# A change to a kernel

A Trainium2 kernel in raw Bass. Each change is traced through the code before it is run; then its result is given, and at the end why.

## The inputs

From the reference program:

~~~python
kernel_name = 'mk_gnn_ffn_d4_gnn_r16_22e692'
~~~

The reference program's inputs, by name, type and shape:

~~~text
x: float32 [3125, 256]
src: int32 [50000]
dst: int32 [50000]
edge_attr_256: float32 [50000, 256]
L0_gnn_W: float32 [256, 8, 32]
L0_gnn_att_src: float32 [8, 32]
L0_gnn_att_dst: float32 [8, 32]
L0_gnn_bias: float32 [256]
L0_ffn_gate_w: float32 [256, 16]
L0_ffn_gate_b: float32 [16]
L0_ffn_w1: float32 [16, 256, 512]
L0_ffn_b1: float32 [16, 512]
L0_ffn_w2: float32 [16, 512, 256]
L0_ffn_b2: float32 [16, 256]
L0_ffn_gamma: float32 [256]
L0_ffn_beta: float32 [256]
L1_gnn_W: float32 [8, 256, 32]
L1_gnn_a_src: float32 [8, 32]
L1_gnn_a_dst: float32 [8, 32]
L1_ffn_Wr: float32 [256, 8]
L1_ffn_br: float32 [8]
L1_ffn_W1: float32 [8, 256, 512]
L1_ffn_b1: float32 [8, 512]
L1_ffn_W2: float32 [8, 512, 256]
L1_ffn_b2: float32 [8, 256]
L1_ffn_gamma: float32 [256]
L1_ffn_beta: float32 [256]
L2_gnn_W1: float32 [256, 8, 32]
L2_gnn_a_src1: float32 [8, 32]
L2_gnn_a_dst1: float32 [8, 32]
L2_gnn_b1: float32 [256]
L2_gnn_W2: float32 [256, 1, 256]
L2_gnn_a_src2: float32 [1, 256]
L2_gnn_a_dst2: float32 [1, 256]
L2_gnn_b2: float32 [256]
L2_ffn_W_gat: float32 [256, 16]
L2_ffn_att_src: float32 [4, 4]
L2_ffn_att_dst: float32 [4, 4]
L2_ffn_b_gat: float32 [16]
L2_ffn_ln_gamma: float32 [16]
L2_ffn_ln_beta: float32 [16]
L2_ffn_W1: float32 [4, 256, 512]
L2_ffn_b1: float32 [4, 512]
L2_ffn_W2: float32 [4, 512, 256]
L2_ffn_b2: float32 [4, 256]
L2_ffn_edge_index: int32 [2, 65536]
L3_gnn_Wq: float32 [256, 256]
L3_gnn_bq: float32 [256]
L3_gnn_Wk: float32 [256, 256]
L3_gnn_bk: float32 [256]
L3_gnn_Wv: float32 [256, 256]
L3_gnn_bv: float32 [256]
L3_gnn_We: float32 [256, 256]
L3_gnn_Ws: float32 [256, 256]
L3_gnn_bs: float32 [256]
L3_ffn_Wr: float32 [256, 8]
L3_ffn_br: float32 [8]
L3_ffn_W1: float32 [8, 256, 256]
L3_ffn_b1: float32 [8, 256]
L3_ffn_g1: float32 [8, 256]
L3_ffn_be1: float32 [8, 256]
L3_ffn_m1: float32 [8, 256]
L3_ffn_v1: float32 [8, 256]
L3_ffn_W2: float32 [8, 256, 256]
L3_ffn_b2: float32 [8, 256]
L3_ffn_g2: float32 [8, 256]
L3_ffn_be2: float32 [8, 256]
L3_ffn_m2: float32 [8, 256]
L3_ffn_v2: float32 [8, 256]
L3_ffn_Wo: float32 [8, 256, 256]
L3_ffn_bo: float32 [8, 256]
~~~

## The kernel

This version passes the check below. Parts that the changes do not touch are left out, as marked.

~~~python
import math
from contextlib import ExitStack
import numpy as np
import concourse.bass as bass
from concourse import mybir
F32 = mybir.dt.float32
BF16 = mybir.dt.bfloat16
I32 = mybir.dt.int32
U32 = mybir.dt.uint32
ALU = mybir.AluOpType
ACT = mybir.ActivationFunctionType
AX = mybir.AxisListType
P = 128
N_NODES = 3125
D = 256
DC = D // P
NT = -(-N_NODES // P)
NPAD = NT * P
LAST = N_NODES - (NT - 1) * P
N_EDGES = 50000
HEADS = 8
C = D // HEADS
ROW = D + HEADS
STEPS = (N_EDGES + NT * (P - 1)) // P + 1
BATCH = 8
SLOTS = 4
# ... lines 27 to 37 left out
NEG = -1.0e30
UN = 5
assert NT % UN == 0
CK = 16
NCK = STEPS // CK
GR = 4
MOE_E = 16
MOE_R = 4
PIECES = 3
MOE_T = (2 * NPAD + MOE_E * (P - 1)) // P
HC = C + 1
HW = HEADS * HC
RW = HW + HEADS
# ... lines 51 to 60 left out
    def sb(self, name, shape, dt=F32):
        return self.stack.enter_context(self.nc.sbuf_tensor(f"{self.name}_{name}", shape, dt))
    def psum(self, name, shape, dt=F32):
        return self.stack.enter_context(self.nc.psum_tensor(f"{self.name}_{name}", shape, dt))
    def sem(self, name):
        return self.stack.enter_context(self.nc.semaphore(f"{self.name}_{name}"))
class Chain:
    def __init__(self, eng, sem):
        self.eng, self.sem, self.n = eng, sem, 0
# ... lines 70 to 84 left out
def over_partitions(ap, n=P):
    return ap.partition_broadcast(n)
def load_constants(nc, K):
    with Phase(nc, "const") as ph:
        ident_zero, ident_set, iota_set = ph.sem("ident_zero"), ph.sem("ident_set"), ph.sem("iota_set")
# ... lines 90 to 112 left out
def edge_schedule(nc, K, x_in, src, dst):
    G4 = 4
    KP = STEPS // G4
# ... lines 116 to 118 left out
    with Phase(nc, "sched") as ph:
# ... lines 120 to 141 left out
        part = ph.sb("part", [KP, G4, NT])
# ... lines 143 to 150 left out
        rows = ph.sb("rows", [KP, G4, 2, P])
        ids = ph.sb("ids", [KP, G4, P])
        valid = ph.sb("valid", [KP, G4, P])
        rel = ph.sb("rel", [KP, G4, P])
        rel1 = ph.sb("rel1", [KP, G4, P])
        rel_b = ph.sb("rel_b", [KP, G4, P], BF16)
# ... lines 157 to 165 left out
        pads, ld, made, dv, offs, rdy = (ph.sem(s) for s in ("pads", "ld", "made", "dv", "offs", "rdy"))
# ... lines 167 to 176 left out
        with nc.Block() as block:
# ... lines 178 to 235 left out
            def _(dve):
# ... lines 237 to 308 left out
                head = ends[:, 0, 0:STEPS].rearrange("h (c k) -> h c k", k=CK)
# ... lines 310 to 349 left out
def norm_and_transpose(nc, K, name, y, xn, xnT, norm=True):
# ... lines 351 to 354 left out
        stats_done, var_ready, std_ready, dv, xn_ready, turned, kept = (
            ph.sem(s) for s in ("stats_done", "var_ready", "std_ready", "dv", "xn_ready", "turned", "kept"))
# ... lines 357 to 388 left out
class TileNorm:
    def __init__(self, nc, ph, y, xn, xnT, eps, groups, depth, ident):
        self.nc, self.y, self.xn, self.xnT, self.eps, self.groups, self.ident = nc, y, xn, xnT, eps, groups, ident
# ... lines 392 to 394 left out
        self.stats_done, self.var_ready, self.std_ready, self.dv, self.xn_ready, self.turned, self.kept = (
            ph.sem("norm_" + s) for s in ("stats_done", "var_ready", "std_ready", "dv", "xn_ready", "turned", "kept"))
# ... lines 397 to 402 left out
    def rows(self, dve, g):
        ts = self.groups[g]
        at = slice(ts[0], ts[-1] + 1)
# ... lines 406 to 411 left out
    def root(self, act, g):
        at = slice(self.groups[g][0], self.groups[g][-1] + 1)
# ... lines 414 to 426 left out
class Kept:
    def __init__(self, nc, stack):
        def sb(name, shape, dt=F32):
            return stack.enter_context(nc.sbuf_tensor(name, shape, dt))
        self.x = sb("x", [P, NT, D])
        self.ident = sb("ident", [P, P])
        self.ones = sb("ones", [P, P])
        self.col = sb("col", [P, P])
        self.row = sb("row", [P, 1])
# ... lines 436 to 453 left out
        self.rel_rows = nc.dram_tensor("rel_rows", (STEPS, P), BF16, kind="Internal").ap()
def norm_project(nc, K, name, y, xn, xnT, norm, w_view, att, att_heads, h_rows, adp, own):
    with Phase(nc, name) as ph:
# ... lines 457 to 461 left out
        rest = ph.sb("rest", [P, NT, HEADS])
        nt = TileNorm(nc, ph, y, xn, xnT, 1e-5, NORM_GROUPS, AHEAD + 1, K.ident[:])
        ps = [ph.psum(f"ps{u}", [P, D + 2 * HEADS]) for u in range(UN)]
        w_in, w_ready, dv, projected, h_kept, stored, ones_set = (
            ph.sem(s) for s in ("w_in", "w_ready", "dv", "projected", "h_kept", "stored", "ones_set"))
        with nc.Block() as block:
# ... lines 468 to 487 left out
            def _(dve):
# ... lines 489 to 502 left out
                for a in range(2):
                    to = w[:, :, D + a * HEADS:D + (a + 1) * HEADS]
                    frm = red[:, a] if att_heads == HEADS else red[:, a].to_broadcast([P, DC, HEADS])
# ... lines 506 to 536 left out
            def _(act):
# ... lines 538 to 541 left out
                for t in range(NT):
# ... lines 543 to 548 left out
                    nc.scalar.copy(h[:, t, HW:RW + HEADS], ps[t % UN][:, D:D + 2 * HEADS]).then_inc(h_kept, 1)
def w_loads(w_view):
    return sum(len(w_view(c)) for c in range(DC)) + 2
class EdgeTerms:
    PER_CHUNK = 4
    WALKS = 4
    TILES = -(-N_EDGES // P)
    def __init__(self, walk, edge_attr, we, rows):
        own = self.PER_CHUNK * (NCK - 2)
        self.attr, self.we, self.rows = edge_attr, we, rows
        head = 2 if walk < self.WALKS - 1 else 1
        assert (self.WALKS - 1) * (2 + own) + own + 1 == self.TILES
        base = walk * (2 + own)
        self.first = base + (2 if head == 2 else 0)
        start = base if head == 2 else self.TILES - 1
        self.head = (start * P, min((start + head) * P, N_EDGES))
    def edges(self, c):
        start = (self.first + c * self.PER_CHUNK) * P
        return slice(start, start + self.PER_CHUNK * P)
# ... lines 568 to 604 stand in the diff
        z = ph.sb("z", [P, CK, HEADS])
        lg = ph.sb("lg", [P, 2, CK, HEADS])
        ad = ph.sb("ad", [P, CK, HEADS])
        last_max = ph.sb("last_max", [P, 2, CK, HEADS]) if loops else None
        local = ph.sb("local", [P, 2, P])
        placed = ph.sb("placed", [P, CK, 2])
        run = ph.sb("run", [HEADS, 2 * CK])
        top = ph.sb("top", [HEADS, 2, 2 * CK])
        top_c = ph.sb("top_c", [HEADS, 1])
        f = ph.sb("f", [HEADS, 1])
        f_diag = ph.sb("f_diag", [HEADS, HEADS])
        first_hot = ph.sb("first_hot", [HEADS, P])
        spread = ph.sb("spread", [HEADS, 2, CK, HEADS])
        init = ph.sb("init", [P, 2])
        fwd = ph.sb("fwd", [P, P])
        seg_max = ph.sb("seg_max", [P, P])
        x = ph.sb("x", [P, CK, HEADS])
# ... lines 622 to 650 stand in the diff
                for c in range(NCK):
# ... lines 652 to 663 stand in the diff
            @block.sync
            def _(sp):
                def head_view(buf, rows):
# ... lines 667 to 683 stand in the diff
                        sp.dma_start(to, frm).then_inc(ea_in[1], 16)
                    if c < NTERM:
                        if c >= 1:
# ... lines 687 to 765 stand in the diff
                    by_edge = maxT.rearrange("p (k h) -> p k h", h=HEADS)
                    if loops:
                        nc.vector.tensor_tensor(last_max[:, m], by_edge, bcast(K.last_t[:, bass.ds(c * CK, CK)], HEADS), ALU.mult)
                    nc.vector.tensor_tensor(x[:], lg[:, m], by_edge, ALU.subtract).then_inc(x_made, 1)
                def weigh(c, i, g):
                    if g == 0:
                        dve.wait_ge(p_made, c + 1)
                    dve.wait_ge(summed, c * CK + (GR * g + SUM0 - GR))
                    nc.vector.tensor_tensor(msg[:, g % 2, :, 0:HW].rearrange("p u (h c) -> p u h c", c=HC),
                                            stage[:, i % SL, g * GR:(g + 1) * GR, 0:HW].rearrange("p u (h c) -> p u h c", c=HC),
                                            bcast(ps_p[:, g * GR:(g + 1) * GR, :], HC), ALU.mult).then_inc(msg_built, 1)
                def rescale(c, blk):
                    dve.wait_ge(f_placed, c + 1)
                    dve.wait_ge(added, c * CK + GR)
                    to = acc[:, bass.ds(blk, 1), 0:HW].rearrange("p a (h c) -> p (a h) c", c=HC)
                    nc.vector.scalar_tensor_tensor(to, bcast(ps_f, HC), 1.0, to, ALU.add, ALU.mult).then_inc(scaled, 1)
                def adds(c, g, blks):
                    def add(u):
                        t = g * GR + u
                        if t == 0:
                            dve.wait_ge(scaled, c + 1)
                        dve.wait_ge(summed, c * CK + (t + 1 + SUM0))
                        dve.wait_ge(added, c * CK + (t + GR))
                        to = acc[:, bass.ds(blks[t], 1), :].rearrange("p a d -> p (a d)")
                        nc.vector.tensor_tensor(to, to, ps_sum[u][:], ALU.add).then_inc(added, 1)
                    return add
                def chunk(c, j, i, after):
# ... lines 793 to 813 stand in the diff
                nc.vector.memset(acc[:], 0.0).then_inc(cleared, 1)
# ... lines 815 to 830 stand in the diff
                    if not (isinstance(c, int) and c == 0):
                        act.wait_ge(summed, c * CK + (GR * g + GR + SUM0 - CK))
                    for u in range(GR):
                        t = c * CK + (g * GR + u)
                        ins = nc.scalar.activation(hot[:, g, u, :], K.col[:], ACT.Abs, bias=K.nrel_t[:, bass.ds(t, 1)])
                    ins.then_inc(hot_near, 1)
                    act.wait_ge(hot_near, c * NG4 + g + 1)
                    nc.scalar.activation(hot[:, g], hot[:, g], ACT.Relu, bias=K.ones[:, 0:1], scale=-1.0).then_inc(hot_built, 1)
                def last_maxima(c, m, g):
                    if loops:
                        act.wait_ge(summed, c * CK + (GR * g + SUM0 - GR))
                        nc.scalar.copy(msg[:, g % 2, :, HW:MW], last_max[:, m, g * GR:(g + 1) * GR, :]).then_inc(w_placed, 1)
                def rescaling(c, m):
                    act.wait_ge(topc_made, c + 1)
                    nc.scalar.activation(f[:], top_c[:], ACT.Exp, bias=top[:, 1 - m, 2 * CK - 1:2 * CK], scale=-1.0).then_inc(f_made, 1)
                def weights(c):
                    act.wait_ge(x_made, c + 1)
                    nc.scalar.activation(ps_p[:], x[:], ACT.Exp).then_inc(p_made, 1)
                def keep_turned(c, h):
                    act.wait_ge(ea_turned, 2 * c + (2 + h))
# ... lines 851 to 876 stand in the diff
                    ins = nc.scalar.copy(eaT[:, u, :, 0:n], ps_e[:].rearrange("p (u c e) -> p u c e", u=2, c=DC)[:, u, :, 0:n])
                ins.then_inc(eaT_kept, 1)
                act.wait_ge(e_made, 1)
                for u, n in enumerate(head_tiles):
                    ins = nc.scalar.copy(e_s[0:n, 1, u, :], ps_e[0:n, u * D:(u + 1) * D])
                ins.then_inc(e_kept, 1)
                rescaling(0, 0)
                edges_hot(0, 0)
# ... lines 885 to 891 left out
            def _(pe):
                def turn_attr(c, m, h, loaded, tiles=(P, P)):
                    if h == 0:
                        pe.wait_ge(ea_in[m], loaded)
                    if not (isinstance(c, int) and c < 0):
                        pe.wait_ge(e_kept, 2 * c + (1 + h))
# ... lines 898 to 906 left out
                    last.then_inc(e_made, 1)
                def expand(c, m, blks):
                    pe.wait_ge(hotT_built, c + 1)
                    if not (isinstance(c, int) and c == 0):
                        pe.wait_ge(lg_made, c)
                    for u in range(CK):
                        last = nc.tensor.matmul(ps_ad[:, u].rearrange("p j h -> p (j h)"), hotT[:, u * P:(u + 1) * P],
                                                adp[:, bass.ds(blks[u], 1)].rearrange("p a j h -> p (a j h)"), start=True, stop=True)
# ... lines 915 to 921 stand in the diff
                def place_tops(c):
                    pe.wait_ge(tops_spread, c + 1)
                    for n in range(2):
                        last = nc.tensor.matmul(ps_init[:, n:n + 1], spread[:, n].rearrange("h k i -> h (k i)"), K.ones[0:HEADS, 0:1], start=True, stop=True)
                    last.then_inc(inits_made, 1)
                def turn_maxima(c):
                    pe.wait_ge(maxed, c + 1)
                    nc.tensor.transpose(maxT, seg_max[:], K.ident[:]).then_inc(max_turned, 1)
                def place_f(c):
                    pe.wait_ge(diag_made, c + 1)
                    nc.tensor.matmul(ps_f, first_hot[:], f_diag[:], start=True, stop=True).then_inc(f_placed, 1)
                def scatter(c, g, first=0, end=GR):
                    if first == 0:
                        pe.wait_ge(hot_built, c * NG4 + g + 1)
                        if loops:
                            pe.wait_ge(w_placed, c * NG4 + g + 1)
                        pe.wait_ge(msg_built, c * NG4 + g + 1)
                    for u in range(first, end):
                        pe.wait_ge(added, c * CK + (g * GR + u + 1))
# ... lines 941 to 959 stand in the diff
                        place_f(c + 1)
# ... lines 961 to 970 stand in the diff
                pe.wait_ge(eaT_kept, 1)
                for u, n in enumerate(head_tiles):
                    for k in range(DC):
                        last = nc.tensor.matmul(ps_e[0:n, u * D:(u + 1) * D], eaT[:, u, k, 0:n], we[:, k, :], start=(k == 0), stop=(k == DC - 1))
# ... lines 975 to 988 stand in the diff
    _, ids = nc.values_load_multi_w_load_instructions(K.blk_row[0:1, bass.ds(c * CK, CK)], engines=(engine,), min_val=0, max_val=NT,
                                                            skip_runtime_bounds_check_because="edge_schedule counts the blocks that a step is past: 0 to NT whatever the edges are")
    return ids
def segment_softmax(nc, K, name, L):
    with Phase(nc, name) as ph:
        lt = ph.sb("lt", [P, RUNE])
        ft = ph.sb("ft", [P, RUNE])
        mask_f = ph.sb("mask_f", [P, RUNE])
# ... lines 997 to 1004 left out
        init = ph.sb("init", [P, 2])
# ... lines 1006 to 1008 left out
        ps_init = ph.psum("ps_init", [P, 2])
        packed, keyin, seg_made, seg_t, segw = (ph.sem(s) for s in ("packed", "keyin", "seg_made", "seg_t", "segw"))
        turned, lt_kept, dv, col_ready, row_ready, carry_ready, init_ready, maxed, turned2, L_less, ex = (
            ph.sem(s) for s in ("turned", "lt_kept", "dv", "col_ready", "row_ready", "carry_ready", "init_ready", "maxed", "turned2", "L_less", "ex"))
        groups = [range(g, min(g + PAIR, RUN)) for g in range(0, RUN, PAIR)]
        by_run = L[:].rearrange("p (k g) h -> p g k h", g=RUN)
        with nc.Block() as block:
            @block.sync
            def _(sp):
                for kk in range(KK):
                    sp.dma_start(keys[kk * HEADS:(kk + 1) * HEADS, :],
                                 over_partitions(K.keys_d[0, kk * RUNE:kk * RUNE + RUNE + 2], HEADS)).then_inc(keyin, 16)
            @block.tensor
            def _(pe):
# ... lines 1023 to 1030 left out
                for a in range(2):
                    if a:
                        pe.wait_ge(segw, 1)
                    nc.tensor.transpose(ps_seg[0:1, :], seg[:, a:a + 1], K.ident[:]).then_inc(seg_t, 1)
# ... lines 1035 to 1060 left out
            def _(dve):
# ... lines 1062 to 1078 left out
                for d in range(2):
                    frm, to, mask = (lt, ft, mask_f) if d == 0 else (ft, lt, mask_r)
# ... lines 1081 to 1102 left out
def aggregate_values(nc, K, name, L, accs, edge_rows):
# ... lines 1104 to 1109 left out
    with Phase(nc, name) as ph:
        stage = ph.sb("stage", [P, SLOTS, BATCH, D])
# ... lines 1112 to 1115 left out
        near, hot_built, weighed, far_weighed, w_placed, summed, zeroed, added = (
            ph.sem(s) for s in ("near", "hot_built", "weighed", "far_weighed", "w_placed", "summed", "zeroed", "added"))
        gathered = [ph.sem(f"gathered{m}") for m in range(SLOTS)]
        with nc.Block() as block:
# ... lines 1120 to 1127 left out
            def _(dve):
                nc.vector.memset(accs[0], 0.0).then_inc(zeroed, 1)
                def weigh(n):
                    dve.wait_ge(gathered[n % SLOTS], 16 * (n // SLOTS + 1))
                    if n >= 2:
                        dve.wait_ge(summed, (n - 2) * BATCH + NEAR)
                    weighted(nc.vector, msg, stage, n, near_part).then_inc(weighed, 1)
                def add(n, ids):
                    for u in range(BATCH):
                        q = n * BATCH + u
                        dve.wait_ge(summed, q + 1)
                        if q == 0:
                            dve.wait_ge(zeroed, 2)
                        if q >= 2:
                            dve.wait_ge(added, q - 1)
                        to = accs[u % 2][:, bass.ds(ids[n % 2 * BATCH + u], 1), :].rearrange("p a d -> p (a d)")
                        nc.vector.tensor_tensor(to, to, ps[u][:], ALU.add).then_inc(added, 1)
# ... lines 1145 to 1193 left out
        dv, inv_made, far = (ph.sem(s) for s in ("dv", "inv_made", "far"))
# ... lines 1195 to 1215 left out
def finish_gat(nc, K, name, acc, eps, bias, out, relu=False, add=True, own_rows=None, own=None):
# ... lines 1217 to 1224 left out
        dv, bias_in, own_in, to_exp, exp_made, inv_made, far = (
            ph.sem(s) for s in ("dv", "bias_in", "own_in", "to_exp", "exp_made", "inv_made", "far"))
# ... lines 1227 to 1301 left out
class Heads:
    def __init__(self, nc, ph, name, loops):
        self.rows = nc.dram_tensor(f"{name}_h_rows", (NPAD, RW), F32, kind="Internal").ap()
        self.adp = ph.sb(f"adp_{name}", [P, NT + 1, PIECES, HEADS], BF16)
        self.own = ph.sb(f"own_{name}", [P, NT, HEADS]) if loops else None
def gat_nodes(nc, K, name, heads, w_view, att, att_heads, src_x, norm=True):
# ... lines 1308 to 1311 left out
def gat_layer(nc, K, name, w_view, att, att_heads, eps, bias, part, relu=False, unused=None):
# ... lines 1313 to 1332 left out
GN = GT * P
HALF = GN // 2
NG = NT // GT
# ... lines 1336 to 1383 left out
        dv, gap_ready, exp_ready = ph.sem("dv"), ph.sem("gap_ready"), ph.sem("exp_ready")
# ... lines 1385 to 1412 left out
        dv, less, ex = ph.sem("dv"), ph.sem("less"), ph.sem("ex")
# ... lines 1414 to 1427 left out
def global_gates(nc, K, name, xnT, wr, br, capacity, gates, picked_w, picked):
    E = 8
    with Phase(nc, name) as ph:
# ... lines 1431 to 1438 left out
        row = ph.sb("row", [1, E + 2])
        ps = ph.psum("ps", [P, 64])
        w_in, dv, feat_ready, made, to_exp, ex, row_ready, spread = (
            ph.sem(n) for n in ("w_in", "dv", "feat_ready", "made", "to_exp", "ex", "row_ready", "spread"))
        with nc.Block() as block:
# ... lines 1444 to 1493 left out
            def _(act):
                for n in range(3):
                    act.wait_ge(to_exp, n + 1)
                    part = r[1][:] if n < 2 else r[1][:, 0:1]
                    nc.scalar.activation(part, part, ACT.Exp).then_inc(ex, 1)
class GatedRows:
    def __init__(self, nc, ph, gates, E, rows, acc, summed):
        self.nc, self.gates, self.E, self.rows, self.acc, self.summed = nc, gates, E, rows, acc, summed
# ... lines 1502 to 1505 left out
    def add(self, dve, r, tile, e):
        dve.wait_ge(self.summed, r + 2)
        row = self.b[:, bass.ds(e, 1), :].rearrange("p a d -> p (a d)")
        self.nc.vector.scalar_tensor_tensor(self.acc[:, tile, :], row, self.gates[:, tile, bass.ds(e, 1)], self.acc[:, tile, :],
                                            ALU.mult, ALU.add).then_inc(self.laid, 1)
        dve.wait_ge(self.laid, r + 1)
# ... lines 1512 to 1537 left out
def experts(nc, K, name, xnT, acc, gates, E, w1, b1, w2, func, F, picked=None, af=None, b2=None):
# ... lines 1539 to 1543 left out
    PER = 2 * NG
# ... lines 1545 to 1552 left out
        claimed, h_made, h_kept, y_done, added, pads_set = (ph.sem(n) for n in ("claimed", "h_made", "h_kept", "y_done", "added", "pads_set"))
# ... lines 1554 to 1664 left out
        both = ph.sb("both", [P, NT, E])
# ... lines 1666 to 1669 left out
        at = ph.sb("at", [P, NT, E])
# ... lines 1671 to 1684 left out
        dv, gap_ready, exp_ready, both_made, counted = (ph.sem(s) for s in ("dv", "gap_ready", "exp_ready", "both_made", "counted"))
# ... lines 1686 to 1759 left out
        sent = [ph.sem(f"sent{g}") for g in range(NT // UN)]
        b_in, turned, kept, made, added = (ph.sem(n) for n in ("b_in", "turned", "kept", "made", "added"))
# ... lines 1762 to 1946 left out
        added = ph.sem("added")
# ... lines 1948 to 2002 left out
        var_ready, std_ready, dv, scaled, rows_made, far, placed, summed = (
            ph.sem(s) for s in ("var_ready", "std_ready", "dv", "scaled", "rows_made", "far", "placed", "summed"))
# ... lines 2005 to 2058 left out
        w_in, made, kept, added = (ph.sem(s) for s in ("w_in", "made", "kept", "added"))
        stored = [ph.sem(f"stored{m}") for m in range(2)]
# ... lines 2061 to 2114 left out
def edge_values(nc, K, name, kv_rows, val_rows, q, L, scale):
    EB = 4
    ES = 2
    UB = 4
# ... lines 2119 to 2122 left out
        rel_b = ph.sb("rel_b", [P, UB, EB * P], BF16)
# ... lines 2124 to 2128 left out
        nrow_made, hot_near, hot_built, q_made, kj_made, v_made, prod_made, red_made, lg_made = (
            ph.sem(s) for s in ("nrow_made", "hot_near", "hot_built", "q_made", "kj_made", "v_made", "prod_made", "red_made", "lg_made"))
        kv_in = [ph.sem(f"kv_in{m}") for m in range(UB)]
        e_in = [ph.sem(f"e_in{m}") for m in range(UB)]
        rel_in = [ph.sem(f"rel_in{m}") for m in range(UB)]
        stored = [ph.sem(f"stored{m}") for m in range(ES)]
# ... lines 2135 to 2158 left out
                def store(n):
                    sp.wait_ge(v_made, n + 1)
                    sp.dma_start(val_rows[n * EB:(n + 1) * EB].rearrange("s p d -> p s d"), vj[:, n % ES]).then_inc(stored[n % ES], 16)
# ... lines 2162 to 2195 left out
                def logits(n):
                    dve.wait_ge(red_made, n + 1)
                    nc.vector.scalar_tensor_tensor(L[:, n * EB:(n + 1) * EB, :], red[:, n % ES], scale, bcast(K.bad_t[:, n * EB:(n + 1) * EB], HEADS),
                                                   ALU.mult, ALU.add).then_inc(lg_made, 1)
# ... lines 2200 to 2224 left out
    PER = 2 * NG
# ... lines 2226 to 2243 left out
        v_in, v_turned, dv, var_ready, std_ready, vec_ready, claimed, h_made, h_kept, y_done, added, pair_set, pads_set, out_stored = (
            ph.sem(n) for n in ("v_in", "v_turned", "dv", "var_ready", "std_ready", "vec_ready", "claimed", "h_made", "h_kept", "y_done", "added", "pair_set",
                                "pads_set", "out_stored"))
# ... lines 2247 to 2370 left out
GH, GE = 4, 4
GV = GH * GE + GH
GTILES = G_EDGES // P
GB = 8
# ... lines 2375 to 2380 left out
        top = keep.sb("top", [P, GH])
# ... lines 2382 to 2390 left out
        top = ph.sb("top", [P, GH])
# ... lines 2392 to 2399 left out
        w_in, w_ready, dv, made, top_ready, turned, diag_ready, spread, nb_ready, stored = (
            ph.sem(s) for s in ("w_in", "w_ready", "dv", "made", "top_ready", "turned", "diag_ready", "spread", "nb_ready", "stored"))
# ... lines 2402 to 2460 left out
def gate_edges(nc, K, name, edge_index, nb, top, src_rows, agg):
# ... lines 2462 to 2464 left out
    HALF = GB // 2
# ... lines 2466 to 2476 left out
        ad = ph.sb("ad", [P, GH, NT])
        lo_b = ph.sb("lo_b", [P, LB, GB * P], BF16)
        hotT = ph.sb("hotT", [P, 3, GB * P])
# ... lines 2480 to 2486 left out
        wide = ph.sb("wide", [P, 2, GB, NT, GV])
# ... lines 2488 to 2492 left out
        e_in, dv, tables, lo_made, lo_turned, loT_made, lo_sent, ad_made, weighed, z_made, p_made, wide_made, summed, loops, total, zm = (
            ph.sem(s) for s in ("e_in", "dv", "tables", "lo_made", "lo_turned", "loT_made", "lo_sent", "ad_made", "weighed", "z_made", "p_made",
                                "wide_made", "summed", "loops", "total", "zm"))
# ... lines 2496 to 2568 left out
                def weigh(n):
                    s = n % 2
                    dve.wait_ge(p_made, n + 1)
                    nc.vector.tensor_tensor(val[s][:, :, 0:W].rearrange("p u (h e) -> p u h e", h=GH),
                                            srow[:, n % 4, :, 0:W].rearrange("p u (h e) -> p u h e", h=GH), bcast(val[s][:, :, W:GV], GE), ALU.mult).then_inc(weighed, 1)
                    dve.wait_ge(weighed, n + 1)
                    dve.wait_ge(summed, 1 + GB * max(n - 1, 0))
                    for u in range(GB):
                        nc.vector.tensor_tensor(wide[:, s, u], bcast(hot_hi[:, n % 3, u, :], GV), val[s][:, u, :].unsqueeze(1).to_broadcast([P, NT, GV]), ALU.mult).then_inc(wide_made, 1)
# ... lines 2578 to 2629 left out
                def expand(n):
                    pe.wait_ge(hotT_made, n + 1)
                    if n >= 2:
                        pe.wait_ge(taken, 2 * (n - 1))
                    for u in range(GB):
                        last = nc.tensor.matmul(ps_d[2 * (n % 2) + u // HALF][:, u % HALF].rearrange("p h t -> p (h t)"), hotT[:, n % 3, u * P:(u + 1) * P],
                                                ad[:].rearrange("p h t -> p (h t)"), start=True, stop=True)
                    last.then_inc(expanded, 1)
# ... lines 2638 to 2658 left out
        lg = ph.sb("lg", [P, NT, 8])
        v_in, dv, var_ready, std_ready = (ph.sem(s) for s in ("v_in", "dv", "var_ready", "std_ready"))
# ... lines 2661 to 2703 left out
        K = Kept(nc, stack)
# ... lines 2705 to 2785 left out
~~~

## The check

Each version is built for the chip and then run in the instruction-level simulator with its race detector on. The run must end, and the outputs must be finite and agree with the reference within bounds. A version can fail by a data race, a semaphore race, a deadlock, NaN or inf, wrong values, a read of memory that it has not written, or a refusal by the build. The simulator fills memory that was never written with NaN and refuses most reads of bytes that still belong to an earlier tile.

## Change 1, to the kernel above

~~~diff
--- before.py
+++ after.py
@@ -568,37 +568,39 @@
 class ZeroRows:
     PIECES = 16
     WIDE = MOE_T * D // PIECES
+    REP, RESTS = 4, 4
     def __init__(self, nc, ph, unused_rows, rest_rows):
         self.nc = nc
-        self.zeros = ph.sb("zeros", [P, self.WIDE])
+        self.zeros = ph.sb("zeros", [P, self.WIDE // self.REP])
         self.set, self.sent = ph.sem("zeros_set"), ph.sem("zeros_sent")
         self.unused = unused_rows.rearrange("r d -> (r d)").rearrange("(n p q) -> n p q", n=self.PIECES, p=P)
-        self.rest = rest_rows.rearrange("r d -> (r d)")
-        self.whole, self.over = divmod(self.rest.shape[0] // P, self.WIDE)
-        self.count = self.PIECES + self.whole + 1
-        assert 0 < self.over
+        per = rest_rows.shape[0] * rest_rows.shape[1] // P
+        parts = next(n for n in range(per // self.zeros.shape[1], per + 1) if per % (self.RESTS * n) == 0 and per // n <= self.zeros.shape[1])
+        self.wide, self.reps = per // parts, parts // self.RESTS
+        self.rest = rest_rows.rearrange("r d -> (r d)").rearrange("(n p q) -> n p q", n=self.RESTS, p=P)
+        self.count = self.PIECES + self.RESTS
     def clear(self, dve):
         self.nc.vector.memset(self.zeros[:], 0.0).then_inc(self.set, 1)
     def send(self, sp, n):
         if n == 0:
             sp.wait_ge(self.set, 1)
         if n < self.PIECES:
-            sp.dma_start(self.unused[n], self.zeros[:]).then_inc(self.sent, 16)
+            sp.dma_start(self.unused[n].rearrange("p (a q) -> p a q", a=self.REP), self.zeros[:].unsqueeze(1).to_broadcast([P, self.REP, self.WIDE // self.REP])).then_inc(self.sent, 16)
         elif n < self.count:
-            at = (n - self.PIECES) * P * self.WIDE
-            wide = self.WIDE if n < self.count - 1 else self.over
-            sp.dma_start(self.rest[at:at + P * wide].rearrange("(p q) -> p q", p=P), self.zeros[:, 0:wide]).then_inc(self.sent, 16)
+            frm = self.zeros[:, 0:self.wide].unsqueeze(1).to_broadcast([P, self.reps, self.wide])
+            sp.dma_start(self.rest[n - self.PIECES].rearrange("p (a q) -> p a q", a=self.reps), frm).then_inc(self.sent, 16)
     def settle(self, sp):
         sp.wait_ge(self.sent, 16 * self.count)
 def gat_edges(nc, K, name, h_rows, adp, acc, loops, part, unused=None):
     MW = HW + (HEADS if loops else 0)
     NG4 = CK // GR
     SUM0 = 16
-    SL, PER = 3, 6
-    assert (NCK - 2) % PER == 0 and PER % SL == 0 and PER % 2 == 0
+    SL, PER = 4, 4
+    REST = 2
+    assert (NCK - REST) % PER == 0 and PER % SL == 0 and PER % 2 == 0
     with Phase(nc, name) as ph:
         stage = ph.sb("stage", [P, SL, CK, RW])
-        rel_b = ph.sb("rel_b", [P, 2, CK * P], BF16)
+        rel_b = ph.sb("rel_b", [P, CK * P], BF16)
         hotT = ph.sb("hotT", [P, CK * P], BF16)
         hot = ph.sb("hot", [P, NG4, GR, P])
         msg = ph.sb("msg", [P, 2, GR, MW])
@@ -622,29 +624,31 @@
         ps_sum = [ph.psum(f"ps_sum{u}", [P, MW]) for u in range(GR)]
         ps_ad = ph.psum("ps_ad", [P, CK, PIECES, HEADS])
         ps_p = ph.psum("ps_p", [P, CK, HEADS])
-        ps_w = ph.psum("ps_w", [P, 2 * P + 2 * CK + 2 + HEADS])
+        ps_w = ph.psum("ps_w", [P, 3 * P + 2 * CK + 2 + HEADS])
         ps_e = ph.psum("ps_e", [P, 2 * D])
         we = ph.sb("we", [P, DC, D])
         ea = ph.sb("ea", [P, 2, EdgeTerms.PER_CHUNK, D])
         eaT = ph.sb("eaT", [P, 2, DC, P])
-        e_s = ph.sb("e_s", [P, 2, EdgeTerms.PER_CHUNK, D])
+        e_s = ph.sb("e_s", [P, 2, EdgeTerms.PER_CHUNK // 2, D])
         head_rows = part.head[1] - part.head[0]
         head_tiles = [P] * (head_rows // P) + ([head_rows % P] if head_rows % P else [])
         NTERM = NCK - 2
         we_in, ea_turned, eaT_kept, e_made, e_kept = (ph.sem(s) for s in ("we_in", "ea_turned", "eaT_kept", "e_made", "e_kept"))
         ea_in = [ph.sem(f"ea_in{m}") for m in range(2)]
         e_stored = [ph.sem(f"e_stored{m}") for m in range(2)]
-        lgT, maxT, ps_ends = ps_w[:, 0:P], ps_w[:, P:2 * P], ps_w[0:HEADS, 2 * P:2 * P + 2 * CK]
-        ps_init, ps_f = ps_w[:, 2 * P + 2 * CK:2 * P + 2 * CK + 2], ps_w[:, 2 * P + 2 * CK + 2:]
+        lgT, maxT, ps_ends = (ps_w[:, 0:P], ps_w[:, P:2 * P]), ps_w[:, 2 * P:3 * P], ps_w[0:HEADS, 3 * P:3 * P + 2 * CK]
+        ps_init, ps_f = ps_w[:, 3 * P + 2 * CK:3 * P + 2 * CK + 2], ps_w[:, 3 * P + 2 * CK + 2:]
         zr = None if unused is None else ZeroRows(nc, ph, unused, K.e_rows[N_EDGES:STEPS * P, :])
         assert zr is None or zr.count <= NCK
-        rel_in = [ph.sem(f"rel_in{m}") for m in range(2)]
+        rel_in = ph.sem("rel_in")
         gathered = [ph.sem(f"gathered{m}") for m in range(SL)]
         (cleared, hotT_built, expanded, lg_made, lg_turned, ends_made, ends_placed, topc_made, tops_spread, f_made, diag_made, f_placed,
-         inits_made, maxed, max_turned, x_made, p_made, scaled, hot_near, hot_built, msg_built, w_placed, summed, added, dv) = (
+         inits_made, maxed, max_turned, x_made, p_made, scaled, hot_near, hot_built, msg_built, w_placed, summed, added,
+         lg_steps, end_steps, top_steps, max_steps) = (
             ph.sem(s) for s in ("cleared", "hotT_built", "expanded", "lg_made", "lg_turned", "ends_made", "ends_placed", "topc_made", "tops_spread",
                                 "f_made", "diag_made", "f_placed", "inits_made", "maxed", "max_turned", "x_made", "p_made", "scaled",
-                                "hot_near", "hot_built", "msg_built", "w_placed", "summed", "added", "dv"))
+                                "hot_near", "hot_built", "msg_built", "w_placed", "summed", "added",
+                                "lg_steps", "end_steps", "top_steps", "max_steps"))
         with nc.Block() as block:
             @block.gpsimd
             def _(pool):
@@ -652,12 +656,6 @@
                     for g in range(NG4):
                         if c >= SL:
                             pool.wait_ge(msg_built, NG4 * (c - SL) + g + 1)
-                            if g == 1:
-                                pool.wait_ge(lg_turned, c - SL + 2)
-                            elif g == 2:
-                                pool.wait_ge(ends_placed, c - SL + 2)
-                            elif g == 3:
-                                pool.wait_ge(inits_made, c - SL + 2)
                         for u in range(g * GR, (g + 1) * GR):
                             nc.gpsimd.indirect_dma_start(out=stage[:, c % SL, u, :], out_offset=None, in_=h_rows,
                                                          in_offset=bass.IndirectOffsetOnAxis(ap=K.src_t[:, c * CK + u:c * CK + u + 1], axis=0)).then_inc(gathered[c % SL], 16)
@@ -667,17 +665,21 @@
                     if len(head_tiles) > 1:
                         return buf[:, 1, 0:len(head_tiles), :], rows.rearrange("(u p) d -> p u d", p=P)
                     return buf[0:head_tiles[0], 1, 0, :], rows
-                def store(c):
-                    sp.wait_ge(e_kept, 2 * c + 3)
+                def store(c, h):
+                    sp.wait_ge(e_kept, 2 * c + (2 + h))
                     if c < 0:
                         frm, to = head_view(e_s, part.rows[part.head[0]:part.head[1], :])
                     else:
-                        frm, to = e_s[:, c % 2], part.rows[part.edges(c), :].rearrange("(u p) d -> p u d", p=P)
-                    sp.dma_start(to, frm).then_inc(e_stored[c % 2], 16)
+                        frm, to = e_s[:, h], part.rows[part.edges(c), :].rearrange("(u p) d -> p u d", p=P)[:, 2 * h:2 * h + 2, :]
+                    sp.dma_start(to, frm).then_inc(e_stored[h], 16)
+                def rel(c):
+                    if c >= 1:
+                        sp.wait_ge(hotT_built, c)
+                    sp.dma_start(rel_b[:], over_partitions(K.rel_rows[c * CK:(c + 1) * CK, :].rearrange("s e -> (s e)"))).then_inc(rel_in, 16)
+                rel(0)
                 for c in range(NCK):
-                    if c >= 2:
-                        sp.wait_ge(hotT_built, c - 1)
-                    sp.dma_start(rel_b[:, c % 2, :], over_partitions(K.rel_rows[c * CK:(c + 1) * CK, :].rearrange("s e -> (s e)"))).then_inc(rel_in[c % 2], 16)
+                    if c + 1 < NCK:
+                        rel(c + 1)
                     if c == 0:
                         sp.dma_start(we[:], part.we.rearrange("(c p) f -> p c f", p=P)).then_inc(we_in, 16)
                         to, frm = head_view(ea, part.attr[part.head[0]:part.head[1], :])
@@ -687,79 +689,71 @@
                             sp.wait_ge(ea_turned, 2 * c - 1)
                         sp.dma_start(ea[:, c % 2], part.attr[part.edges(c), :].rearrange("(u p) d -> p u d", p=P)).then_inc(ea_in[c % 2], 16)
                     if 1 <= c < 2:
-                        store(-1)
+                        store(-1, 1)
                     if 3 <= c < NTERM + 3:
-                        store(c - 3)
+                        store(c - 3, 0)
+                        store(c - 3, 1)
                     if zr is not None:
                         zr.send(sp, c)
                 for c in range(NCK - 3, NTERM):
-                    store(c)
+                    store(c, 0)
+                    store(c, 1)
                 for m in range(2):
-                    sp.wait_ge(e_stored[m], 16 * (NTERM // 2 + 1))
+                    sp.wait_ge(e_stored[m], 16 * (NTERM + 1))
                 if zr is not None:
                     zr.settle(sp)
             @block.vector
             def _(dve):
-                SEG2 = 2
-                STEP = SEG2 + 2 + 2 + 2
                 def nodes_hot(c, j, i):
-                    m = i % 2
-                    dve.wait_ge(rel_in[m], j * (PER // 2 * 16) + (i // 2 * 16 + 16))
+                    dve.wait_ge(rel_in, j * (PER * 16) + (i * 16 + 16))
                     if not (isinstance(c, int) and c == 0):
                         dve.wait_ge(expanded, c)
-                    nc.vector.tensor_scalar(hotT[:], rel_b[:, m, :], K.row[:], None, ALU.is_equal).then_inc(hotT_built, 1)
+                    nc.vector.tensor_scalar(hotT[:], rel_b[:], K.row[:], None, ALU.is_equal).then_inc(hotT_built, 1)
                 def logits(c, j, i):
                     m = i % 2
                     dve.wait_ge(expanded, c + 1)
-                    nc.vector.tensor_reduce(ad[:], ps_ad[:].rearrange("p k j h -> p k h j"), AX.X, ALU.add).then_inc(dv, 1)
+                    nc.vector.tensor_reduce(ad[:], ps_ad[:].rearrange("p k j h -> p k h j"), AX.X, ALU.add).then_inc(lg_steps, 1)
                     dve.wait_ge(gathered[i % SL], j * (PER // SL * 16 * CK) + (i // SL * 16 * CK + 16 * CK))
-                    dve.wait_ge(dv, c * STEP + 1)
-                    nc.vector.tensor_tensor(z[:], stage[:, i % SL, :, HW:RW], ad[:], ALU.add).then_inc(dv, 1)
-                    dve.wait_ge(dv, c * STEP + 2)
+                    dve.wait_ge(lg_steps, c * 2 + 1)
+                    nc.vector.tensor_tensor(z[:], stage[:, i % SL, :, HW:RW], ad[:], ALU.add).then_inc(lg_steps, 1)
+                    dve.wait_ge(lg_steps, c * 2 + 2)
                     nc.vector.scalar_tensor_tensor(lg[:, m], z[:], 0.2, z[:], ALU.mult, ALU.max).then_inc(lg_made, 1)
                 def tile_ends(c, i, add):
                     cut_f, cut_r = (K.cuts[:, bass.ds(c, 1), a, :].rearrange("p c e -> p (c e)") for a in range(2))
                     dve.wait_ge(lg_turned, c + 1)
-                    nc.vector.tensor_tensor_scan(local[:, 1, :], cut_f, lgT, NEG, ALU.add, ALU.max).then_inc(dv, 1)
+                    nc.vector.tensor_tensor_scan(local[:, 1, :], cut_f, lgT[i % 2], NEG, ALU.add, ALU.max).then_inc(end_steps, 1)
                     add(0)
-                    nc.vector.tensor_tensor_scan(local[:, 0, :][:, ::-1], cut_r, lgT[:, ::-1], NEG, ALU.add, ALU.max).then_inc(dv, 1)
+                    nc.vector.tensor_tensor_scan(local[:, 0, :][:, ::-1], cut_r, lgT[i % 2][:, ::-1], NEG, ALU.add, ALU.max).then_inc(end_steps, 1)
                     add(1)
-                    dve.wait_ge(dv, c * STEP + SEG2 + 2)
+                    dve.wait_ge(end_steps, c * 2 + 2)
                     cols = local[:].rearrange("p a e -> p (a e)")[:, 0:2 * P:2 * P - 1]
                     nc.vector.tensor_tensor(placed[:], cols.unsqueeze(1).to_broadcast([P, CK, 2]), bcast(K.of_tile[:], 2), ALU.mult).then_inc(ends_made, 1)
                     add(2)
                     add(3)
-                def tile_tops(c, i, add):
+                def tile_tops(c, i):
                     m = i % 2
                     link_f, link_r = (link[:, bass.ds(c, 1), :].rearrange("p c e -> p (c e)") for link in (K.links_f, K.links_r))
                     before = top[:, 1 - m, 2 * CK - 1:2 * CK]
                     dve.wait_ge(ends_placed, c + 1)
-                    nc.vector.tensor_tensor_scan(run[:], link_f, ps_ends, before, ALU.add, ALU.max).then_inc(dv, 1)
-                    dve.wait_ge(dv, c * STEP + SEG2 + 3)
-                    nc.vector.tensor_tensor_scan(top[:, m, :][:, ::-1], link_r, run[:][:, ::-1], NEG, ALU.add, ALU.max).then_inc(dv, 1)
-                    add(0)
-                    dve.wait_ge(dv, c * STEP + SEG2 + 4)
+                    nc.vector.tensor_tensor_scan(run[:], link_f, ps_ends, before, ALU.add, ALU.max).then_inc(top_steps, 1)
+                    dve.wait_ge(top_steps, c * 2 + 1)
+                    nc.vector.tensor_tensor_scan(top[:, m, :][:, ::-1], link_r, run[:][:, ::-1], NEG, ALU.add, ALU.max).then_inc(top_steps, 1)
+                    dve.wait_ge(top_steps, c * 2 + 2)
                     nc.vector.scalar_tensor_tensor(top_c[:], top[:, m, 0:1], link_f[:, 0:1], before, ALU.add, ALU.max).then_inc(topc_made, 1)
                     by_end = top[:, m, :].rearrange("h (k j) -> h j k", j=2)
                     nc.vector.tensor_tensor(spread[:], bcast(by_end, HEADS), K.head_of[:].unsqueeze(1).to_broadcast([HEADS, 2, CK, HEADS]),
                                             ALU.mult).then_inc(tops_spread, 1)
-                    for u in range(1, GR):
-                        add(u)
-                def edge_maxima(c, i, add):
+                def edge_maxima(c, i):
                     cut_f, cut_r = (K.cuts[:, bass.ds(c, 1), a, :].rearrange("p c e -> p (c e)") for a in range(2))
                     nc.vector.tensor_scalar(first_hot[:], K.col[0:HEADS, :], K.first_rel[:, bass.ds(c, 1)], None, ALU.is_equal)
                     dve.wait_ge(inits_made, c + 1)
-                    nc.vector.tensor_copy(init[:], ps_init).then_inc(dv, 1)
-                    add(0)
-                    dve.wait_ge(dv, c * STEP + SEG2 + 5)
-                    nc.vector.tensor_tensor_scan(fwd[:], cut_f, lgT, init[:, 0:1], ALU.add, ALU.max).then_inc(dv, 1)
-                    add(1)
+                    nc.vector.tensor_copy(init[:], ps_init).then_inc(max_steps, 1)
+                    dve.wait_ge(max_steps, c * 2 + 1)
+                    nc.vector.tensor_tensor_scan(fwd[:], cut_f, lgT[i % 2], init[:, 0:1], ALU.add, ALU.max).then_inc(max_steps, 1)
                     dve.wait_ge(f_made, c + 1)
                     nc.vector.scalar_tensor_tensor(f_diag[:], K.ident[0:HEADS, 0:HEADS], f[:], K.ident[0:HEADS, 0:HEADS], ALU.mult, ALU.subtract).then_inc(diag_made, 1)
-                    dve.wait_ge(dv, c * STEP + SEG2 + 6)
+                    dve.wait_ge(max_steps, c * 2 + 2)
                     nc.vector.tensor_tensor_scan(seg_max[:][:, ::-1], cut_r, fwd[:][:, ::-1], init[:, 1:2], ALU.add, ALU.max).then_inc(maxed, 1)
-                    add(2)
-                    add(3)
                 def exponents(c, i):
                     m = i % 2
                     dve.wait_ge(max_turned, c + 1)
@@ -793,21 +787,30 @@
                     weigh(c, i, 0)
                     blks = block_ids(nc, mybir.EngineType.DVE, K, c)
                     rescale(c, blks[0])
+                    if after >= 2:
+                        logits(c + 2, j, i + 2)
                     if after >= 1:
-                        logits(c + 1, j, i + 1)
-                    for g, step in enumerate((tile_ends, tile_tops, edge_maxima)):
-                        weigh(c, i, g + 1)
-                        if after >= 1:
-                            step(c + 1, i + 1, adds(c, g, blks))
-                        else:
-                            for u in range(GR):
-                                adds(c, g, blks)(u)
+                        tile_tops(c + 1, i + 1)
+                    weigh(c, i, 1)
+                    if after >= 3:
+                        nodes_hot(c + 3, j, i + 3)
+                    for u in range(GR):
+                        adds(c, 0, blks)(u)
+                    weigh(c, i, 2)
+                    if after >= 2:
+                        tile_ends(c + 2, i + 2, adds(c, 1, blks))
+                    else:
+                        for u in range(GR):
+                            adds(c, 1, blks)(u)
+                    if after >= 1:
+                        edge_maxima(c + 1, i + 1)
+                    weigh(c, i, 3)
+                    for u in range(GR):
+                        adds(c, 2, blks)(u)
                     if after >= 1:
                         exponents(c + 1, i + 1)
-                    if after >= 2:
-                        nodes_hot(c + 2, j, i + 2)
                     for u in range(GR):
-                        adds(c, GR - 1, blks)(u)
+                        adds(c, 3, blks)(u)
                 if zr is not None:
                     zr.clear(dve)
                 nc.vector.memset(top[:], NEG).then_inc(cleared, 1)
@@ -815,16 +818,22 @@
                 dve.wait_ge(cleared, 2)
                 dve.sem_inc(added, GR)
                 nodes_hot(0, 0, 0)
+                nodes_hot(1, 0, 1)
                 logits(0, 0, 0)
-                for step in (tile_ends, tile_tops, edge_maxima):
-                    step(0, 0, lambda u: None)
-                nodes_hot(1, 0, 1)
+                tile_ends(0, 0, lambda u: None)
+                tile_tops(0, 0)
+                edge_maxima(0, 0)
+                nodes_hot(2, 0, 2)
+                logits(1, 0, 1)
                 exponents(0, 0)
-                with dve.Fori(0, (NCK - 2) // PER) as j:
+                tile_ends(1, 1, lambda u: None)
+                with dve.Fori(0, (NCK - REST) // PER - 1) as j:
                     for i in range(PER):
-                        chunk(j * PER + i, j, i, 2)
-                chunk(NCK - 2, (NCK - 2) // PER, 0, 1)
-                chunk(NCK - 1, (NCK - 2) // PER, 1, 0)
+                        chunk(j * PER + i, j, i, 3)
+                LAST = (NCK - REST) // PER - 1
+                for i in range(PER + REST):
+                    c = LAST * PER + i
+                    chunk(c, LAST, i, min(3, NCK - 1 - c))
             @block.scalar
             def _(act):
                 def edges_hot(c, g):
@@ -851,26 +860,26 @@
                     nc.scalar.copy(eaT[:].rearrange("p u c e -> p (u c e)"), ps_e[:]).then_inc(eaT_kept, 1)
                 def keep_terms(c, m, h, stored):
                     act.wait_ge(e_made, 2 * c + (2 + h))
-                    if h == 0:
-                        act.wait_ge(e_stored[m], stored)
-                    nc.scalar.copy(e_s[:, m, 2 * h:2 * h + 2, :], ps_e[:].rearrange("p (u d) -> p u d", d=D)).then_inc(e_kept, 1)
+                    act.wait_ge(e_stored[h], stored)
+                    nc.scalar.copy(e_s[:, h], ps_e[:].rearrange("p (u d) -> p u d", d=D)).then_inc(e_kept, 1)
                 def chunk(c, m, after, j=None):
                     last_maxima(c, m, 0)
+                    if after:
+                        rescaling(c + 1, 1 - m)
                     for g in range(1, NG4):
                         if j is not None and g == 3:
                             keep_turned(c, 0)
                         edges_hot(c, g)
                         last_maxima(c, m, g)
                     if j is not None:
-                        keep_terms(c, m, 0, j * 16 + 16)
+                        keep_terms(c, m, 0, j * 32 + (16 * m + 16))
                     if after:
-                        rescaling(c + 1, 1 - m)
                         edges_hot(c + 1, 0)
                         if j is not None:
                             keep_turned(c, 1)
                         weights(c + 1)
                     if j is not None:
-                        keep_terms(c, m, 1, None)
+                        keep_terms(c, m, 1, j * 32 + (16 * m + 16))
                 act.sem_inc(e_stored[0], 16)
                 act.wait_ge(ea_turned, 1)
                 for u, n in enumerate(head_tiles):
@@ -915,7 +924,7 @@
                     last.then_inc(expanded, 1)
                 def turn_logits(c, m):
                     pe.wait_ge(lg_made, c + 1)
-                    nc.tensor.transpose(lgT, lg[:, m].rearrange("p k h -> p (k h)"), K.ident[:]).then_inc(lg_turned, 1)
+                    nc.tensor.transpose(lgT[m], lg[:, m].rearrange("p k h -> p (k h)"), K.ident[:]).then_inc(lg_turned, 1)
                 def place_ends(c):
                     pe.wait_ge(ends_made, c + 1)
                     nc.tensor.matmul(ps_ends, K.of_head[:], placed[:].rearrange("p k j -> p (k j)"), start=True, stop=True).then_inc(ends_placed, 1)
@@ -941,19 +950,20 @@
                         nc.tensor.matmul(ps_sum[u][:], hot[:, g, u, :], msg[:, g % 2, u, :], start=True, stop=True).then_inc(summed, 1)
                 def chunk(c, m, after, j=None):
                     scatter(c, 0)
+                    if after >= 2:
+                        turn_logits(c + 2, m)
                     if after >= 1:
-                        turn_logits(c + 1, 1 - m)
+                        place_tops(c + 1)
                     if after >= 2:
                         turn_attr(c, m, 0, j * 16 + 16 * (m + 1))
                     scatter(c, 1)
-                    if after >= 1:
-                        place_ends(c + 1)
+                    if after >= 3:
+                        expand(c + 3, m, block_ids(nc, mybir.EngineType.PE, K, c + 3))
                     if after >= 2:
                         attr_terms(c, 0)
                     scatter(c, 2)
-                    if after >= 1:
-                        place_tops(c + 1)
                     if after >= 2:
+                        place_ends(c + 2)
                         turn_attr(c, m, 1, None)
                     scatter(c, 3, 0, GR // 2)
                     if after >= 1:
@@ -961,10 +971,7 @@
                         turn_maxima(c + 1)
                     scatter(c, 3, GR // 2)
                     if after >= 2:
-                        blks = block_ids(nc, mybir.EngineType.PE, K, c + 2)
-                    if after >= 2:
                         attr_terms(c, 1)
-                        expand(c + 2, m, blks)
                 pe.sem_inc(summed, SUM0)
                 pe.wait_ge(we_in, 16)
                 turn_attr(-1, 1, 0, 16, head_tiles)
@@ -975,14 +982,20 @@
                 last.then_inc(e_made, 1)
                 expand(0, 0, block_ids(nc, mybir.EngineType.PE, K, 0))
                 turn_logits(0, 0)
+                expand(1, 1, block_ids(nc, mybir.EngineType.PE, K, 1))
                 place_ends(0)
                 place_tops(0)
                 place_f(0)
                 turn_maxima(0)
-                expand(1, 1, block_ids(nc, mybir.EngineType.PE, K, 1))
-                with pe.Fori(0, NCK // 2 - 1) as j:
+                turn_logits(1, 1)
+                expand(2, 0, block_ids(nc, mybir.EngineType.PE, K, 2))
+                place_ends(1)
+                with pe.Fori(0, NCK // 2 - 2) as j:
                     for m in range(2):
-                        chunk(j * 2 + m, m, 2, j)
+                        chunk(j * 2 + m, m, 3, j)
+                LAST = NCK // 2 - 2
+                chunk(NCK - 4, 0, 3, LAST)
+                chunk(NCK - 3, 1, 2, LAST)
                 chunk(NCK - 2, 0, 1)
                 chunk(NCK - 1, 1, 0)
 def block_ids(nc, engine, K, c):
~~~

### Trace

1. Hunks in order.
- `ZeroRows`: smaller `zeros`, broadcast DMA sources, new `rest` view, `count`.
- Header: `SL, PER = 4, 4`, `REST = 2`, `stage` gains a slot, `rel_b` drops to one buffer.
- PSUM and semaphores: `ps_w` grows to `3 * P + 2 * CK + 2 + HEADS`, `lgT` becomes a pair, `e_s` is split by half, `rel_in` is one semaphore, and `dv` splits into `lg_steps`, `end_steps`, `top_steps`, `max_steps`.
- Pool: three pacing waits removed.
- SP: `store(c, h)`, `rel(c)`, final waits.
- DVE: `logits` and `tile_ends` run two chunks ahead, `nodes_hot` three; loop of `PER` 4 plus a tail.
- ACT: `rescaling` moved; `keep_terms` waits `e_stored[h]` in both halves.
- PE: `turn_logits(c + 2)`, `place_ends(c + 2)`, `expand(c + 3)`, new prologue and tail.

2. Constants. STEPS = 53175 // 128 + 1 = 416, NCK = 26, NTERM = 24. `(NCK - REST) % PER` is 24 % 4 = 0. The DVE loop covers c = 0..19; the tail covers 20..25 with `after` 3, 3, 3, 2, 1, 0. The PE loop covers 0..21, then 22 (3), 23 (2), 24 (1), 25 (0). The engines agree on the trips.

3. `ZeroRows`. MOE_T = 65, so WIDE = 1040 and `zeros` holds 260 columns. The rest has 53248 - 50000 = 3248 rows; with 256 columns, `per` = 6496. The search starts at 24; 28 is the first fit (4 * 28 divides 6496, 6496 // 28 = 232 ≤ 260). Then `reps` = 7 and 7 * 232 = 1624 = 6496 / 4. `count` = 20 ≤ 26. A DMA source may repeat elements, so the broadcast is legal.

4. Space. RW = 272, so `stage` grows by 17408 bytes per partition. `zeros` gives back 3120, `rel_b` 4096, `e_s` 4096. In the pass that has `ZeroRows` the net is about 6 KiB; the total cannot be formed from the printed lines. `ps_w` is 426 fp32 = 1704 bytes, inside one 2048-byte bank.

5. `rel_b` with one buffer. `rel(c)` waits `hotT_built` ≥ c, so chunk c-1 has been read before the overwrite and only one load is in flight. For c + 3 at j, i, the wait is 64j + 16(i + 3) + 16 = 16(c + 4), the exact full count. `dve.wait_ge(rel_in, j * (PER * 16) + (i * 16 + 16))` closes this.

6. `stage` slots and the removed pool waits. Refilling slot c % 4 waits `msg_built` of chunk c-4. The `z` read in `logits(c - 4)` ran in DVE chunk c-6 and was waited for through `lg_steps`. `gathered` at c + 2 = 25 (LAST 5, index 5) asks 5 * 256 + 256 + 256 = 1792 = 7 * 256, right for slot 1's seventh fill. No stale read appears.

7. `lg` and the split counters. `logits(c + 2)` overwrites the buffer of chunk c; `exponents(c)` read it in DVE chunk c-1, and `tile_ends(c)` had waited `lg_turned` ≥ c + 1. Each new counter rises by two per chunk, matching `c * 2 + 1` and `c * 2 + 2`.

8. Does a PE write into `ps_w` now meet a DVE read there? In the prologue PE `turn_logits(1, 1)` needs only `lg_made` ≥ 2, while DVE goes from `logits(1, 0, 1)` to `exponents(0, 0)`, which reads `maxT` in the same bank. Likewise `turn_logits(2)` follows `lg_made` while DVE `tile_tops(1)` reads `ps_ends`. The bytes are disjoint, but the Trainium skill's PSUM page states that two engines on one bank and quadrant at once collide whatever the columns. Nothing printed orders these pairs, so a bank conflict is possible, depending on timing and on how the detector treats banks.

9. Now the edge-term stores, with `e_s` halved. Who frees `e_s[:, h]`? `keep_terms(c, m, h, stored)` waits `e_stored[h]` ≥ `j * 32 + (16 * m + 16)` = 16(c + 1). `e_stored[0]` gets 16 from `act.sem_inc(e_stored[0], 16)` and 16 per `store(k, 0)`; `e_stored[1]` gets its first 16 from `store(-1, 1)`. So `keep_terms(c)` needs `store(c - 1)` to have completed. Previously a buffer was shared with chunk c-2, so there was one chunk more of slack.

10. When is that store issued? SP issues `store(c - 3, 0)` in iteration c, so `store(0, 0)` belongs to iteration 3. Earlier in the same iteration stands `sp.wait_ge(ea_turned, 2 * c - 1)`, here ≥ 5. What raises `ea_turned` to 5? The head turn gives 1, as `act.wait_ge(ea_turned, 1)` shows. The consumer `act.wait_ge(ea_turned, 2 * c + (2 + h))` shows chunk 0 giving 2 and 3, and chunk 1 giving 4 and 5. Value 5 is therefore `turn_attr(1, 1, 1, None)` on PE. The incrementing line itself is left out, but these waits fix its count.

11. What does that turn wait for? `pe.wait_ge(e_kept, 2 * c + (1 + h))` with c = 1, h = 1 asks 4. `e_kept` is 1 after the head, 2 and 3 after chunk 0's two `keep_terms`, and 4 only after `keep_terms(1, 1, 0, 32)`. That call waits `e_stored[0]` ≥ 32. Only 16 exists until `store(0, 0)`.

12. The circle: ACT `keep_terms(1, 1, 0)` waits for `store(0, 0)`; SP cannot reach it before `ea_turned` ≥ 5; PE cannot do that turn before `e_kept` ≥ 4; `e_kept` 4 comes from that same ACT copy. Could another issue break it? The other store calls are `store(-1, 1)` at iteration 1 and the tail loop after all iterations; neither supplies it. Chunk 0 passes, because `keep_terms(0, 0, 0)` asks 16 and `keep_terms(0, 0, 1)` asks 16 from `store(-1, 1)`. Chunk 1 stops on every schedule.

13. Remaining place: `nodes_hot(c + 3)` waits `expanded` ≥ c + 3, supplied by `expand(c + 2)` in PE chunk c-1 or the prologue. That pair does not cycle. `rel(4)` in SP iteration 3 waits `hotT_built` ≥ 4, from `nodes_hot(3)` in DVE chunk 0, so SP does arrive at the blocking `ea_turned` wait.

14. Weighing. The `ps_w` bank overlap would come earlier in time but is only possible. The wait cycle among SP, PE and ACT is certain at chunk 1 of the first edge pass. The forecast is a run that stops with engines waiting on each other, with a reported PSUM conflict as the lesser alternative.

Verdict before the run: it deadlocks (chance of passing: 4 in 100).

### Result

The version failed with a data race.

~~~text
PsumBankConflict: PSUM bank conflict (core 0): PE WRITE(l0_edges_ps_w) and the earlier DVE READ(l0_edges_ps_w) both use PSUM bank 6, partitions 0-31, and nothing orders them: the earlier instruction is DVE instruction #199 and engine PE is only synchronized with DVE instructions through #198.
Prior Instruction I-2494 : DVE TensorTensor wait:S[l0_edges_max_turned]>=1 out=[dt.float32@l0_edges_x_set:[[128, 128], [1, 128]]] in=[dt.float32@l0_edges_lg_set:[[256, 128], [1, 128]], dt.float32@l0_edges_ps_w_set+256:[[426, 128], [1, 128]]] op=AluOpType.subtract  update:S[l0_edges_x_made]++1
Current Instruction I-5840 :  PE Matmult wait:S[l0_edges_lg_made]>=2 out=[dt.float32@l0_edges_ps_w_set+128:[[426, 128], [1, 128]]] in=[dt.float32@ident_set:[[128, 128], [1, 128]], dt.float32@l0_edges_lg_set+128:[[256, 128], [1, 128]]] start_tensor_calc=True stop_tensor_calc=True is_transpose=True tile_size=(128, 128) tile_position=(0, 0)  update:S[l0_edges_lg_turned]++1
~~~

## Trying a fix

Step 8 found it: I-5840 is `turn_logits(1, 1)` writing `ps_w+128` on `lg_made`>=2; I-2494 is the subtract of `exponents(0, 0)` reading `maxT` at `ps_w+256`. `place_ends` before `edge_maxima` or `rescale` slips likewise. Reordering supplies every order; earlier stores cut the circle of step 12.

~~~diff
--- before.py
+++ after.py
@@ -685,4 +685,7 @@
                         to, frm = head_view(ea, part.attr[part.head[0]:part.head[1], :])
                         sp.dma_start(to, frm).then_inc(ea_in[1], 16)
+                    if 3 <= c < NTERM + 3:
+                        store(c - 3, 0)
+                        store(c - 3, 1)
                     if c < NTERM:
                         if c >= 1:
@@ -691,7 +694,4 @@
                     if 1 <= c < 2:
                         store(-1, 1)
-                    if 3 <= c < NTERM + 3:
-                        store(c - 3, 0)
-                        store(c - 3, 1)
                     if zr is not None:
                         zr.send(sp, c)
@@ -822,10 +822,10 @@
                 logits(0, 0, 0)
                 tile_ends(0, 0, lambda u: None)
+                logits(1, 0, 1)
                 tile_tops(0, 0)
+                nodes_hot(2, 0, 2)
+                tile_ends(1, 1, lambda u: None)
                 edge_maxima(0, 0)
-                nodes_hot(2, 0, 2)
-                logits(1, 0, 1)
                 exponents(0, 0)
-                tile_ends(1, 1, lambda u: None)
                 with dve.Fori(0, (NCK - REST) // PER - 1) as j:
                     for i in range(PER):
@@ -951,9 +951,8 @@
                 def chunk(c, m, after, j=None):
                     scatter(c, 0)
-                    if after >= 2:
-                        turn_logits(c + 2, m)
                     if after >= 1:
                         place_tops(c + 1)
                     if after >= 2:
+                        turn_logits(c + 2, m)
                         turn_attr(c, m, 0, j * 16 + 16 * (m + 1))
                     scatter(c, 1)
@@ -964,9 +963,10 @@
                     scatter(c, 2)
                     if after >= 2:
-                        place_ends(c + 2)
                         turn_attr(c, m, 1, None)
                     scatter(c, 3, 0, GR // 2)
                     if after >= 1:
                         place_f(c + 1)
+                        if after >= 2:
+                            place_ends(c + 2)
                         turn_maxima(c + 1)
                     scatter(c, 3, GR // 2)
@@ -986,9 +986,9 @@
                 place_ends(0)
                 place_tops(0)
-                place_f(0)
-                turn_maxima(0)
                 turn_logits(1, 1)
                 expand(2, 0, block_ids(nc, mybir.EngineType.PE, K, 2))
+                place_f(0)
                 place_ends(1)
+                turn_maxima(0)
                 with pe.Fori(0, NCK // 2 - 2) as j:
                     for m in range(2):
~~~

Each PE write to `ps_w` now follows a DVE signal given after the last read, and the next read waits for a PE signal given after the write: `tops_spread` to `lg_turned`, `diag_made` or `maxed` to `max_turned`. `store(c - 3, h)` precedes the `ea_turned` wait and needs only chunk c - 3. No buffer or total count changes. Left-out lines of ACT and of `attr_terms` remain the risk; a pass is expected. Chance of passing: 85 in 100.

The patched version passed the check.

The run confirms the reordered `ps_w` accesses and the earlier stores together; neither was tested alone, and the patched version was not run on a chip. The patch cures the conflict and keeps the lookahead. It gives up freedom: `turn_logits(c + 2)` now waits behind `tops_spread`, `place_ends(c + 2)` behind `diag_made`, and the `ea` load behind both stores of chunk c - 3. The forecast's signal list omits three cases: `turn_logits(0, 0)`, which runs from `lg_made` to `lg_turned`, `place_ends(0)`, which runs from `ends_made` to `ends_placed`, and `place_tops(25)`, which runs from `tops_spread` to `inits_made`, as no `turn_logits` follows it.

## Why change 1 failed

The rule comes from the Trainium skill's PSUM page: accesses of two engines to one bank and quadrant need an order between them, even at different columns. A wait covers only what the other engine did up to that increment.

In the original kernel `logits(1, ...)` came after `exponents(0, 0)` on DVE, so `lg_made` ≥ 2 covered the read.

A run on the chip can go wrong: the page gives `PSUM_COLLISION` and wrong read data when such accesses overlap. Whether these two overlap in time was not run.

The trace in hindsight. Step 8 named the exact pair, `turn_logits(1, 1)` against `exponents(0, 0)`, and then weakened it to "a bank conflict is possible, depending on timing". Step 14 carried that into the ranking. The race detector needs only a missing order, and the printed prologues show it missing. This pair comes in the prologue, before the chunk-1 stop, so step 14 should have put it first.

The wait cycle of steps 9 to 12 recounts correctly from the printed waits: `ea_turned` ≥ 5, `e_kept` ≥ 4, `e_stored[0]` ≥ 32. It was not run by itself, since the race ended the first run. The patched version does not have it: in iteration 3 `store(0, 0)` stands ahead of the `ea_turned` wait and asks only `e_kept` ≥ 2, which chunk 0 supplies.

To carry over. When a change lets PE run a stage further ahead into a PSUM bank shared by several views, list every DVE read of that bank still to come when the PE write's semaphore rises, and see whether each waits for a PE increment given after that write, or PE has waited before that write for a DVE increment given after the read. An unordered pair in the prologue is met before a deadlock in the loop.
